# A change to a kernel

A Trainium2 kernel in Tile. Each change is traced through the code before it is run; then its result is given, and at the end why.

## The inputs

From the reference program:

~~~python
kernel_name = 'mk_seq_postln_d1_jaxref_r4_21fde0'
_drawn_inputs = setup_inputs
def setup_inputs(seed: int=0):
    np.random.seed(seed)
    _w = jnp.asarray
    def _L0_attn_setup():
        import jax, jax.numpy as jnp
        import numpy as np
        D_MODEL = 512
        NUM_HEADS = 16
        HEAD_DIM = D_MODEL // NUM_HEADS
        def _rotary(x, head_dim):
            T = x.shape[-2]
            pos = jnp.arange(T, dtype=jnp.float32)[:, None]
            dim = jnp.arange(head_dim // 2, dtype=jnp.float32)[None, :]
            angle = pos * (1.0 / jnp.power(10000.0, 2.0 * dim / head_dim))
            cos = jnp.cos(angle)
            sin = jnp.sin(angle)
            x1 = x[..., :head_dim // 2]
            x2 = x[..., head_dim // 2:]
            return jnp.concatenate([x1 * cos - x2 * sin, x2 * cos + x1 * sin], axis=-1)
        key = jax.random.key(seed)
        ks = jax.random.split(key, 9)
        B, T, D, H, HD = (2, 512, D_MODEL, NUM_HEADS, HEAD_DIM)
        s = 1.0 / np.sqrt(D)
        return {'x': jax.random.normal(ks[0], (B, T, D), jnp.float32), 'Wq': jax.random.normal(ks[1], (D, D), jnp.float32) * s, 'bq': jnp.zeros((D,), jnp.float32), 'Wk': jax.random.normal(ks[2], (D, HD), jnp.float32) * s, 'bk': jnp.zeros((HD,), jnp.float32), 'Wv': jax.random.normal(ks[3], (D, HD), jnp.float32) * s, 'bv': jnp.zeros((HD,), jnp.float32), 'Wo': jax.random.normal(ks[4], (D, D), jnp.float32) * s, 'bo': jnp.zeros((D,), jnp.float32)}
    _L0_attn_in = _L0_attn_setup()
    def _L0_ffn_setup():
        import jax, jax.numpy as jnp
        import numpy as np
        EPS = 1e-08
        def _quantize(w):
            gamma = jnp.mean(jnp.abs(w))
            return jnp.clip(jnp.round(w / (gamma + EPS)), -1.0, 1.0)
        def _bitlinear(x, w):
            return jnp.matmul(x, _quantize(w).T)
        key = jax.random.key(seed)
        k1, k2, k3, k4 = jax.random.split(key, 4)
        d, h = (512, 1408)
        x = jax.random.normal(k1, (4, 512, d), dtype=jnp.float32)
        w1 = jax.random.normal(k2, (h, d), dtype=jnp.float32)
        w2 = jax.random.normal(k3, (h, d), dtype=jnp.float32)
        w3 = jax.random.normal(k4, (d, h), dtype=jnp.float32)
        return {'x': x, 'w1': w1, 'w2': w2, 'w3': w3}
    _L0_ffn_in = _L0_ffn_setup()
    _d = {'L0_attn_x': _L0_attn_in['x'], 'L0_attn_Wq': _L0_attn_in['Wq'], 'L0_attn_bq': _L0_attn_in['bq'], 'L0_attn_Wk': _L0_attn_in['Wk'], 'L0_attn_bk': _L0_attn_in['bk'], 'L0_attn_Wv': _L0_attn_in['Wv'], 'L0_attn_bv': _L0_attn_in['bv'], 'L0_attn_Wo': _L0_attn_in['Wo'], 'L0_attn_bo': _L0_attn_in['bo'], 'L0_ffn_w1': _L0_ffn_in['w1'], 'L0_ffn_w2': _L0_ffn_in['w2'], 'L0_ffn_w3': _L0_ffn_in['w3']}
    _x0 = _d['L0_attn_x']
    _d['L0_attn_x'] = jax.random.normal(jax.random.fold_in(jax.random.key(seed), 1), (4, 512, 512), dtype=_x0.dtype)
    del _x0
    return _d
def setup_inputs(seed=0):
    import zlib
    import numpy as np
    out = dict(_drawn_inputs(seed))
    spreads = {'L0_attn_bq': (0.0, 0.553),
     'L0_attn_bk': (0.0, 0.764),
     'L0_attn_bv': (0.0, 0.1),
     'L0_attn_bo': (0.0, 0.1)}
    factors = {}
    for name, (base, spread) in spreads.items():
        noise = np.random.default_rng([zlib.crc32(name.encode()), seed]).standard_normal(out[name].shape)
        drawn = base * np.exp(spread * noise) if base else spread * noise
        out[name] = jnp.asarray(drawn.astype(out[name].dtype))
    for name, factor in factors.items():
        out[name] = (out[name] * factor).astype(out[name].dtype)
    return out
~~~

## The kernel

This version passes the check below.

~~~python
from contextlib import ExitStack
import concourse.bass as bass
import concourse.tile as tile
from concourse import mybir
from concourse.bass import ts
from concourse.masks import make_identity
from concourse._compat import with_exitstack
F32 = mybir.dt.float32
F32R = mybir.dt.float32r
BF16 = mybir.dt.bfloat16
AF = mybir.ActivationFunctionType
ALU = mybir.AluOpType
AX = mybir.AxisListType
PSUM = bass.MemoryType.PSUM
DRAM = bass.MemoryType.DRAM
P = 128
HD = 32
HALF = HD // 2
LN_EPS = 1e-5
Q_EPS = 1e-8
@with_exitstack
def postln_block(
    ctx: ExitStack,
    tc: tile.TileContext,
    x: bass.AP,
    xT: bass.AP,
    wq: bass.AP,
    bq: bass.AP,
    wkv: bass.AP,
    bkv: bass.AP,
    wo: bass.AP,
    bo: bass.AP,
    wf: bass.AP,
    cos: bass.AP,
    sin: bass.AP,
    out: bass.AP,
):
    nc = tc.nc
    B, T, D = x.shape
    NC = D // P
    NT = T // P
    NF = wf.shape[1]
    NG = P // HD
    SCALE = 1.0 / float(HD) ** 0.5
    W = 512
    const = ctx.enter_context(tc.tile_pool(name="const", bufs=1))
    small = ctx.enter_context(tc.tile_pool(name="small", bufs=2))
    work = ctx.enter_context(tc.tile_pool(name="work", bufs=2))
    xp = ctx.enter_context(tc.tile_pool(name="xp", bufs=9))
    t8 = ctx.enter_context(tc.tile_pool(name="t8", bufs=4))
    hp = ctx.enter_context(tc.tile_pool(name="hp", bufs=15))
    wp = ctx.enter_context(tc.tile_pool(name="wp", bufs=4))
    esp = ctx.enter_context(tc.tile_pool(name="esp", bufs=4))
    dram = ctx.enter_context(tc.tile_pool(name="dram", bufs=1, space=DRAM))
    ps_sc = ctx.enter_context(tc.tile_pool(name="ps_sc", bufs=2, space=PSUM))
    ps_acc = ctx.enter_context(tc.tile_pool(name="ps_acc", bufs=1, space=PSUM))
    ps_mm = ctx.enter_context(tc.tile_pool(name="ps_mm", bufs=2, space=PSUM))
    def mm(out, lhsT, rhs, start, stop):
        tc.keep_in_program_order(nc.tensor.matmul(out, lhsT=lhsT, rhs=rhs, start=start, stop=stop))
    def transpose(out, in_, identity):
        tc.keep_in_program_order(nc.tensor.transpose(out, in_, identity))
    ident = const.tile([P, P], F32, name="ident")
    make_identity(nc, ident)
    ones = const.tile([P, P], F32, name="ones")
    nc.gpsimd.memset(ones, 1.0)
    ones_r = const.tile([P, P], F32R, name="ones_r")
    nc.gpsimd.memset(ones_r.bitcast(F32), 1.0)
    eps_t = const.tile([P, 1], F32, name="eps_t")
    nc.gpsimd.memset(eps_t, LN_EPS)
    wkv_sb = const.tile([P, NC, P], F32, name="wkv_sb")
    wq_sb = const.tile([P, NC, D], F32, name="wq_sb")
    wo_sb = const.tile([P, NC, D], F32, name="wo_sb")
    bq_sb = const.tile([P, NC], F32, name="bq_sb")
    bkv_sb = const.tile([P, 1], F32, name="bkv_sb")
    bo_sb = const.tile([P, D], F32, name="bo_sb")
    cos_sb = const.tile([P, T], F32, name="cos_sb")
    sin_sb = const.tile([P, T], F32, name="sin_sb")
    def load_xT(b):
        t = t8.tile([P, NC, T], F32, tag="t8", name="xT")
        for c in range(NC):
            nc.sync.dma_start(out=t[:, c, :], in_=xT[b, :, c, :])
        return t
    nc.sync.dma_start(out=wkv_sb, in_=wkv.rearrange("(c p) m -> p c m", p=P))
    xTs = {0: load_xT(0)}
    nc.sync.dma_start(out=bkv_sb, in_=bkv)
    nc.sync.dma_start(out=bq_sb, in_=bq)
    nc.sync.dma_start(out=cos_sb, in_=cos)
    nc.sync.dma_start(out=sin_sb, in_=sin)
    for c in range(NC):
        nc.sync.dma_start(out=wq_sb[:, c, :], in_=wq[ts(c, P), :])
    kept = [[dram.tile([P, W], F32R, name=f"w{m}_{f}") for f in range(NF)] for m in range(3)]
    def quantized(m):
        part = small.tile([P, NF], F32, tag="part", name="part")
        raws = []
        for f in range(NF):
            raw = hp.tile([P, W], F32, tag="h", name="raw")
            nc.sync.dma_start(out=raw, in_=wf[m, f])
            junk = small.tile([P, W], BF16, tag="junk", name="junk", bufs=1)
            nc.scalar.activation(junk, raw, AF.Abs, accum_out=part[:, f : f + 1])
            raws.append(raw)
        yield
        row = small.tile([P, 1], F32, tag="row", name="row")
        nc.vector.tensor_reduce(row, part, AX.X, ALU.add)
        pg = ps_mm.tile([P, 1], F32, tag="mm", name="pg")
        mm(pg, ones, row, True, True)
        gamma = small.tile([P, 1], F32, tag="gamma", name="gamma")
        nc.vector.tensor_scalar(gamma, pg, 1.0 / (NF * W * P), Q_EPS, ALU.mult, ALU.add)
        hi = small.tile([P, 1], F32, tag="hi", name="hi")
        lo = small.tile([P, 1], F32, tag="lo", name="lo")
        nc.vector.tensor_scalar(hi, gamma, 0.5, None, ALU.mult)
        nc.vector.tensor_scalar(lo, gamma, -0.5, None, ALU.mult)
        yield
        for f, raw in enumerate(raws):
            neg = small.tile([P, W], BF16, tag="neg", name="neg")
            nc.vector.tensor_scalar(neg, raw, lo, None, ALU.is_lt)
            q = wp.tile([P, W], F32R, tag="q", name="q", bufs=2)
            nc.vector.scalar_tensor_tensor(q, raw, hi, neg, ALU.is_gt, ALU.subtract)
            nc.sync.dma_start(out=kept[m][f].bitcast(F32), in_=q.bitcast(F32))
            if f % 2:
                yield
    swap = [(i + HALF) % HD for i in range(HD)]
    class Batch:
        pass
    def project_in(b, s):
        if b not in xTs:
            xTs[b] = load_xT(b)
        xTb = xTs.pop(b)
        s.kT = work.tile([P, T], F32, tag="kT", name="kT")
        pk = ps_mm.tile([P, T], F32, tag="mm", name="pk")
        for c in range(NC):
            mm(pk, wkv_sb[:, c, :], xTb[:, c, :], c == 0, c == NC - 1)
        kv = work.tile([P, T], F32, tag="rot_a", name="kv")
        sw = work.tile([P, T], F32, tag="rot_b", name="sw")
        nc.scalar.activation(kv, pk, AF.Identity, bias=bkv_sb)
        yield
        n = P - HD
        cs = work.tile([P, T], F32, tag="rot_c", name="cs", bufs=1)
        nc.gpsimd.tensor_tensor(cs[0:n], kv[0:n], cos_sb[0:n], ALU.mult)
        nc.vector.stream_shuffle(sw[0:n], kv[0:n], swap)
        nc.vector.tensor_tensor(sw[0:n], sw[0:n], sin_sb[0:n], ALU.mult)
        nc.vector.tensor_tensor(s.kT[0:n], cs[0:n], sw[0:n], ALU.add)
        nc.vector.tensor_tensor(s.kT[n:P], cs[0:HD], sw[0:HD], ALU.add)
        s.qT = t8.tile([P, NC, T], F32, tag="t8", name="qT")
        s.q_ready = 0
        for c in range(NC):
            pq = ps_mm.tile([P, T], F32, tag="mm", name="pq")
            for d in range(NC):
                mm(pq, wq_sb[:, d, ts(c, P)], xTb[:, d, :], d == 0, d == NC - 1)
            r = work.tile([P, T], F32, tag="rot_a", name="r")
            w = work.tile([P, T], F32, tag="rot_b", name="w")
            nc.scalar.activation(r, pq, AF.Identity, bias=bq_sb[:, c : c + 1])
            nc.vector.stream_shuffle(w, r, swap)
            nc.gpsimd.tensor_tensor(r, r, cos_sb, ALU.mult)
            nc.vector.tensor_tensor(w, w, sin_sb, ALU.mult)
            nc.vector.tensor_tensor(s.qT[:, c, :], r, w, ALU.add)
            if c == 0:
                pv = ps_mm.tile([P, NT, HD], F32, tag="mm", name="pv")
                for t in range(NT):
                    transpose(pv[:, t, :], kv[n:P, ts(t, P)], ident[n:P, n:P])
                s.v = work.tile([P, NT, HD], F32, tag="v", name="v")
                nc.scalar.copy(s.v, pv)
            s.q_ready = c + 1
            yield
    def maxima(s):
        mx = work.tile([P, NC, NG, NT], F32, tag="mx", name="mx")
        s.negm = [None] * NC
        def spread(c):
            pm = ps_mm.tile([NG * NT, P], F32, tag="mm", name="pm")
            transpose(pm, mx[:, c].rearrange("p i t -> p (i t)"), ident)
            mH = small.tile([NG * NT, P], F32R, tag="mH", name="mH")
            mL = small.tile([NG * NT, P], F32R, tag="mL", name="mL")
            nc.scalar.mul(mH, pm, -1.0)
            nc.vector.scalar_tensor_tensor(mL, pm, -1.0, mH.bitcast(F32), ALU.mult, ALU.subtract)
            s.negm[c] = work.tile([P, T], F32R, tag="negm", name="negm", bufs=5)
            for i in range(NG):
                for n, m in enumerate((mH, mL)):
                    nc.sync.dma_start(
                        out=s.negm[c].bitcast(F32)[HD * i + n : HD * i + n + 1, :].rearrange(
                            "o (t k) -> o t k", k=P
                        ),
                        in_=m.bitcast(F32)[ts(i, NT), :],
                    )
        for c in range(NC):
            for t in range(NT):
                assert s.q_ready > c
                for j in range(2):
                    ps = ps_sc.tile([P, 2, T], F32, tag="sc", name="ps")
                    for i in range(2):
                        rows = ts(2 * j + i, HD)
                        mm(ps[:, i, :], s.qT[rows, c, ts(t, P)], s.kT[rows, :], True, True)
                    nc.vector.tensor_reduce(mx[:, c, 2 * j : 2 * j + 2, t], ps, AX.X, ALU.max)
                if t == 1 and c > 0:
                    spread(c - 1)
                yield
        s.spread_last = lambda: spread(NC - 1)
    def attend(s):
        s.ctxT = t8.tile([P, NC, T], F32, tag="t8", name="ctxT")
        acc, den = {}, {}
        def scores(c, t):
            pss = []
            for j in range(2):
                ps = ps_sc.tile([P, 2, T], F32, tag="sc", name="ps")
                pss.append(ps)
                for i in range(2):
                    rows = ts(2 * j + i, HD)
                    mm(ps[:, i, :], s.kT[rows, ts(t, P)], s.qT[rows, c, :], True, False)
            for j, ps in enumerate(pss):
                for i in range(2):
                    rows = slice(HD * (2 * j + i), HD * (2 * j + i) + 2)
                    mm(ps[:, i, :], ones_r[rows, :], s.negm[c][rows, :], False, True)
            es = []
            for ps in pss:
                e = esp.tile([P, 2, T], F32, tag="es", name="es")
                nc.scalar.activation(e, ps, AF.Exp, scale=SCALE)
                es.append(e)
            return es
        def weigh(c, t, es):
            if t == 0:
                acc[c] = ps_acc.tile([P, T], F32, tag="acc", name="acc")
                den[c] = ps_acc.tile([P, T], F32, tag="den", name="den")
            for a, left in ((acc[c], s.v[:, t, :]), (den[c], ones[:, 0:HD])):
                for i in range(NG):
                    mm(a[ts(i, HD), :], left, es[i // 2][:, i % 2, :], t == 0, t == NT - 1)
            if t == NT - 1:
                rden = work.tile([P, T], F32, tag="rden", name="rden")
                nc.scalar.copy(rden, den[c])
                nc.scalar.copy(s.ctxT[:, c, :], acc[c])
                nc.vector.reciprocal(rden, rden)
                nc.vector.tensor_tensor(s.ctxT[:, c, :], s.ctxT[:, c, :], rden, ALU.mult)
        last = None
        for c in range(NC):
            for t in range(NT):
                es = scores(c, t)
                if last is not None:
                    weigh(*last)
                last = (c, t, es)
                yield
        weigh(*last)
        yield
    def layernorm(hs, mv):
        rstd = small.tile([P, NT], F32, tag="rstd", name="rstd")
        nc.scalar.activation(rstd, mv[:, :, 1], AF.Sqrt, bias=eps_t)
        nc.vector.reciprocal(rstd, rstd)
        for t, h in enumerate(hs):
            nc.vector.tensor_scalar(
                h, h, mv[:, t, 0:1], rstd[:, t : t + 1], ALU.subtract, ALU.mult
            )
    def stats(h, mv, t):
        st = small.tile([P, 6], F32, tag="st", name="st", bufs=4)
        nc.vector.bn_stats(st, h)
        nc.vector.bn_aggr(mv[:, t, :], st)
    def project_out(b, s):
        s.x = []
        for t in range(NT):
            xt = xp.tile([P, D], F32, tag="x", name="xt")
            nc.sync.dma_start(out=xt, in_=x[b, ts(t, P), :])
            nc.gpsimd.tensor_tensor(xt, xt, bo_sb, ALU.add)
            s.x.append(xt)
        mv = small.tile([P, NT, 2], F32, tag="mv", name="mv")
        for t in range(NT):
            po = ps_mm.tile([P, D], F32, tag="mm", name="po")
            for c in range(NC):
                mm(po, s.ctxT[:, c, ts(t, P)], wo_sb[:, c, :], c == 0, c == NC - 1)
            nc.vector.tensor_tensor(s.x[t], s.x[t], po, ALU.add)
            stats(s.x[t], mv, t)
            if t == NT - 1:
                layernorm(s.x, mv)
            yield
    def split(head, tail, whole):
        nc.scalar.copy(head, whole)
        nc.vector.tensor_tensor(tail, whole, head.bitcast(F32), ALU.subtract)
    def feed_forward(b, s):
        y = [work.tile([P, NC, T], F32R, tag=f"y{i}", name=f"y{i}", bufs=1) for i in range(2)]
        for t in range(NT):
            pt = ps_mm.tile([P, NC, P], F32, tag="mm", name="pt")
            for c in range(NC):
                transpose(pt[:, c, :], s.x[t][:, ts(c, P)], ident)
            split(y[0][:, :, ts(t, P)], y[1][:, :, ts(t, P)], pt)
            yield
        mv = small.tile([P, NT, 2], F32, tag="mv2", name="mv2")
        half = (NF + 1) // 2
        for fs in (range(half), range(half, NF)):
            h = []
            for f in fs:
                ps = []
                for m in range(2):
                    w = wp.tile([P, NC, P], F32R, tag="wg", name="wg")
                    nc.sync.dma_start(
                        out=w.bitcast(F32).rearrange("p c m -> p (c m)"),
                        in_=kept[m][f].bitcast(F32),
                    )
                    g = ps_mm.tile([P, T], F32, tag="mm", name="gu")
                    for c in range(NC):
                        for i, part in enumerate(y):
                            mm(g, w[:, c, :], part[:, c, :], c == 0 and i == 0, c == NC - 1 and i == 1)
                    ps.append(g)
                    if m == 0:
                        th = work.tile([P, T], F32, tag="th", name="th")
                        nc.scalar.activation(th, g, AF.Tanh, scale=0.5)
                        yield
                hw = work.tile([P, T], F32, tag="hw", name="hw")
                nc.vector.scalar_tensor_tensor(hw, th, 1.0, ps[1], ALU.add, ALU.mult)
                parts = [hp.tile([P, T], F32R, tag="h", name=f"h{i}") for i in range(2)]
                split(*parts, hw)
                h.append(parts)
                yield
            w3 = []
            for f in fs:
                w = wp.tile([P, W], F32R, tag="wd", name="wd", bufs=7)
                nc.sync.dma_start(out=w.bitcast(F32), in_=kept[2][f].bitcast(F32))
                w3.append(w)
            for t in range(NT):
                po = ps_mm.tile([P, D], F32, tag="mm", name="po")
                for n, w in enumerate(w3):
                    for i in range(2):
                        mm(
                            po,
                            h[n][i][:, ts(t, P)],
                            w,
                            n == 0 and i == 0,
                            n == len(w3) - 1 and i == 1,
                        )
                nc.vector.scalar_tensor_tensor(s.x[t], po, 0.5, s.x[t], ALU.mult, ALU.add)
                if fs[0]:
                    stats(s.x[t], mv, t)
                    if t == NT - 1:
                        layernorm(s.x, mv)
                        for u in range(NT):
                            nc.sync.dma_start(out=out[b, ts(u, P), :], in_=s.x[u])
                yield
    def chain(*gens):
        for g in gens:
            yield from g
    def take(gen, n=1):
        for _ in range(n):
            next(gen, None)
    batches = [Batch() for _ in range(B)]
    weights = chain(*(quantized(m) for m in range(3)))
    first = project_in(0, batches[0])
    take(first, 3)
    take(weights)
    nc.sync.dma_start(out=wo_sb, in_=wo.rearrange("(c p) m -> p c m", p=P))
    nc.sync.dma_start(out=bo_sb, in_=bo.partition_broadcast(P))
    fill = chain(first, project_in(1, batches[1]))
    for b in range(B):
        s = batches[b]
        for n, _ in enumerate(maxima(s)):
            take(fill)
            if b == 0 and n > 3:
                take(weights)
        take(fill)
        s.spread_last()
        take(fill, 2)
        for _ in attend(s):
            take(fill)
            take(weights)
        take(fill)
        for _ in project_out(b, s):
            take(fill)
        if b + 1 < B:
            fill = chain(
                fill,
                *([project_in(b + 2, batches[b + 2])] if b + 2 < B else []),
                feed_forward(b, s),
            )
    for _ in chain(fill, feed_forward(B - 1, batches[B - 1])):
        pass
def kernel(
    L0_attn_x, L0_attn_Wq, L0_attn_bq, L0_attn_Wk, L0_attn_bk, L0_attn_Wv, L0_attn_bv,
    L0_attn_Wo, L0_attn_bo, L0_ffn_w1, L0_ffn_w2, L0_ffn_w3,
):
    import numpy as np
    import concourse.bacc as bacc
    from concourse.bass_utils import run_bass_kernel_spmd
    f32 = np.float32
    B, T, D = L0_attn_x.shape
    F = L0_ffn_w1.shape[0]
    NC, NF = D // P, F // P
    pos = np.arange(T, dtype=f32)[:, None]
    dim = np.arange(HALF, dtype=f32)[None, :]
    angle = pos * (f32(1.0) / np.power(f32(10000.0), f32(2.0) * dim / f32(HD)))
    c, s = np.cos(angle).T, np.sin(angle).T
    cos = np.tile(np.concatenate([c, c]), (P // HD, 1))
    sin = np.tile(np.concatenate([-s, s]), (P // HD, 1))
    def tiles(w):
        return np.asarray(w).reshape(NF, P, NC, P).transpose(0, 3, 2, 1).reshape(NF, P, D)
    wk, wv = np.asarray(L0_attn_Wk), np.asarray(L0_attn_Wv)
    bk, bv = np.asarray(L0_attn_bk), np.asarray(L0_attn_bv)
    ins = {
        "x": L0_attn_x,
        "xT": np.asarray(L0_attn_x).reshape(B, T, NC, P).transpose(0, 3, 2, 1),
        "wq": L0_attn_Wq,
        "bq": np.asarray(L0_attn_bq).reshape(-1, P).T,
        "wkv": np.concatenate([wk, wk, wk, wv], axis=1),
        "bkv": np.concatenate([bk, bk, bk, bv])[:, None],
        "wo": L0_attn_Wo,
        "bo": L0_attn_bo,
        "wf": np.stack(
            [tiles(L0_ffn_w1), tiles(L0_ffn_w2), np.asarray(L0_ffn_w3).T.reshape(NF, P, D)]
        ),
        "cos": cos,
        "sin": sin,
    }
    nc = bacc.Bacc("TRN2", target_bir_lowering=False, num_devices=1)
    arrays, args = {}, []
    for name, a in ins.items():
        a = np.ascontiguousarray(a)
        arrays[f"in_{name}"] = a
        args.append(
            nc.dram_tensor(f"in_{name}", a.shape, mybir.dt.from_np(a.dtype), kind="ExternalInput").ap()
        )
    args.append(nc.dram_tensor("out_0", L0_attn_x.shape, F32, kind="ExternalOutput").ap())
    with tile.TileContext(nc) as tc:
        postln_block(tc, *args)
    r = run_bass_kernel_spmd(nc, [arrays], core_ids=[0])
    return r.results[0]["out_0"]
~~~

## The check

Each version is built for the chip and then run in the instruction-level simulator with its race detector on. The run must end, and the outputs must be finite and agree with the reference within bounds. A version can fail by a data race, a semaphore race, a deadlock, NaN or inf, wrong values, a read of memory that it has not written, or a refusal by the build. The simulator fills memory that was never written with NaN and refuses most reads of bytes that still belong to an earlier tile. Tile gives a tile its slot at its first write; tiles of one tag take their slots in the order in which the code first writes them, while other ready work may be reordered; a deadlock over slots is found when the kernel is built.

## Change 1, to the kernel above

~~~diff
--- before.py
+++ after.py
@@ -46,11 +46,10 @@
     const = ctx.enter_context(tc.tile_pool(name="const", bufs=1))
     small = ctx.enter_context(tc.tile_pool(name="small", bufs=2))
     work = ctx.enter_context(tc.tile_pool(name="work", bufs=2))
-    xp = ctx.enter_context(tc.tile_pool(name="xp", bufs=9))
-    t8 = ctx.enter_context(tc.tile_pool(name="t8", bufs=4))
-    hp = ctx.enter_context(tc.tile_pool(name="hp", bufs=15))
+    xp = ctx.enter_context(tc.tile_pool(name="xp", bufs=8))
+    hp = ctx.enter_context(tc.tile_pool(name="hp", bufs=14))
     wp = ctx.enter_context(tc.tile_pool(name="wp", bufs=4))
-    esp = ctx.enter_context(tc.tile_pool(name="esp", bufs=4))
+    esp = ctx.enter_context(tc.tile_pool(name="esp", bufs=6))
     dram = ctx.enter_context(tc.tile_pool(name="dram", bufs=1, space=DRAM))
     ps_sc = ctx.enter_context(tc.tile_pool(name="ps_sc", bufs=2, space=PSUM))
     ps_acc = ctx.enter_context(tc.tile_pool(name="ps_acc", bufs=1, space=PSUM))
@@ -75,13 +74,15 @@
     bo_sb = const.tile([P, D], F32, name="bo_sb")
     cos_sb = const.tile([P, T], F32, name="cos_sb")
     sin_sb = const.tile([P, T], F32, name="sin_sb")
+    class Batch:
+        pass
+    batches = [Batch() for _ in range(B)]
     def load_xT(b):
-        t = t8.tile([P, NC, T], F32, tag="t8", name="xT")
+        batches[b].xT = work.tile([P, NC, T], F32, tag="xT", name="xT", bufs=1)
         for c in range(NC):
-            nc.sync.dma_start(out=t[:, c, :], in_=xT[b, :, c, :])
-        return t
+            nc.sync.dma_start(out=batches[b].xT[:, c, :], in_=xT[b, :, c, :])
     nc.sync.dma_start(out=wkv_sb, in_=wkv.rearrange("(c p) m -> p c m", p=P))
-    xTs = {0: load_xT(0)}
+    load_xT(0)
     nc.sync.dma_start(out=bkv_sb, in_=bkv)
     nc.sync.dma_start(out=bq_sb, in_=bq)
     nc.sync.dma_start(out=cos_sb, in_=cos)
@@ -109,50 +110,54 @@
         lo = small.tile([P, 1], F32, tag="lo", name="lo")
         nc.vector.tensor_scalar(hi, gamma, 0.5, None, ALU.mult)
         nc.vector.tensor_scalar(lo, gamma, -0.5, None, ALU.mult)
-        yield
         for f, raw in enumerate(raws):
+            if f % 2 == 0:
+                yield
             neg = small.tile([P, W], BF16, tag="neg", name="neg")
-            nc.vector.tensor_scalar(neg, raw, lo, None, ALU.is_lt)
-            q = wp.tile([P, W], F32R, tag="q", name="q", bufs=2)
+            (nc.gpsimd if m < 2 else nc.vector).tensor_scalar(neg, raw, lo, None, ALU.is_lt)
+            q = wp.tile([P, W], F32R, tag="wg", name="q")
             nc.vector.scalar_tensor_tensor(q, raw, hi, neg, ALU.is_gt, ALU.subtract)
             nc.sync.dma_start(out=kept[m][f].bitcast(F32), in_=q.bitcast(F32))
-            if f % 2:
-                yield
     swap = [(i + HALF) % HD for i in range(HD)]
-    class Batch:
-        pass
-    def project_in(b, s):
-        if b not in xTs:
-            xTs[b] = load_xT(b)
-        xTb = xTs.pop(b)
-        s.kT = work.tile([P, T], F32, tag="kT", name="kT")
+    def rotated(outs, src, bias, r, n, pool):
+        w = work.tile([P, T], F32, tag="rot_b", name="w")
+        a = work.tile([P, T], F32, tag="rot_c", name="a", bufs=1)
+        if pool:
+            nc.gpsimd.tensor_tensor(a[0:n], r[0:n], cos_sb[0:n], ALU.mult)
+        else:
+            nc.vector.scalar_tensor_tensor(a[0:n], src[0:n], bias[0:n], cos_sb[0:n], ALU.add, ALU.mult)
+        nc.vector.stream_shuffle(w[0:n], r[0:n], swap)
+        nc.vector.tensor_tensor(w[0:n], w[0:n], sin_sb[0:n], ALU.mult)
+        for out, rows in outs:
+            nc.vector.tensor_tensor(out, a[rows], w[rows], ALU.add)
+    def project_in(b):
+        s = batches[b]
+        n = P - HD
         pk = ps_mm.tile([P, T], F32, tag="mm", name="pk")
         for c in range(NC):
-            mm(pk, wkv_sb[:, c, :], xTb[:, c, :], c == 0, c == NC - 1)
+            mm(pk, wkv_sb[:, c, :], s.xT[:, c, :], c == 0, c == NC - 1)
+            if c == 1:
+                yield -1.8
         kv = work.tile([P, T], F32, tag="rot_a", name="kv")
-        sw = work.tile([P, T], F32, tag="rot_b", name="sw")
         nc.scalar.activation(kv, pk, AF.Identity, bias=bkv_sb)
-        yield
-        n = P - HD
-        cs = work.tile([P, T], F32, tag="rot_c", name="cs", bufs=1)
-        nc.gpsimd.tensor_tensor(cs[0:n], kv[0:n], cos_sb[0:n], ALU.mult)
-        nc.vector.stream_shuffle(sw[0:n], kv[0:n], swap)
-        nc.vector.tensor_tensor(sw[0:n], sw[0:n], sin_sb[0:n], ALU.mult)
-        nc.vector.tensor_tensor(s.kT[0:n], cs[0:n], sw[0:n], ALU.add)
-        nc.vector.tensor_tensor(s.kT[n:P], cs[0:HD], sw[0:HD], ALU.add)
-        s.qT = t8.tile([P, NC, T], F32, tag="t8", name="qT")
+        s.kT = work.tile([P, T], F32, tag="kT", name="kT")
+        rotated(
+            [(s.kT[0:n], slice(0, n)), (s.kT[n:P], slice(0, HD))], pk, bkv_sb, kv, n, b == 0
+        )
+        yield 1.8
+        s.qT = work.tile([P, NC, T], F32, tag="qT", name="qT")
         s.q_ready = 0
         for c in range(NC):
             pq = ps_mm.tile([P, T], F32, tag="mm", name="pq")
             for d in range(NC):
-                mm(pq, wq_sb[:, d, ts(c, P)], xTb[:, d, :], d == 0, d == NC - 1)
+                mm(pq, wq_sb[:, d, ts(c, P)], s.xT[:, d, :], d == 0, d == NC - 1)
+                if d == 1:
+                    yield -1.8
             r = work.tile([P, T], F32, tag="rot_a", name="r")
-            w = work.tile([P, T], F32, tag="rot_b", name="w")
             nc.scalar.activation(r, pq, AF.Identity, bias=bq_sb[:, c : c + 1])
-            nc.vector.stream_shuffle(w, r, swap)
-            nc.gpsimd.tensor_tensor(r, r, cos_sb, ALU.mult)
-            nc.vector.tensor_tensor(w, w, sin_sb, ALU.mult)
-            nc.vector.tensor_tensor(s.qT[:, c, :], r, w, ALU.add)
+            rotated(
+                [(s.qT[:, c, :], slice(0, P))], pq, bq_sb[:, c : c + 1], r, P, b == 0
+            )
             if c == 0:
                 pv = ps_mm.tile([P, NT, HD], F32, tag="mm", name="pv")
                 for t in range(NT):
@@ -160,83 +165,90 @@
                 s.v = work.tile([P, NT, HD], F32, tag="v", name="v")
                 nc.scalar.copy(s.v, pv)
             s.q_ready = c + 1
-            yield
-    def maxima(s):
-        mx = work.tile([P, NC, NG, NT], F32, tag="mx", name="mx")
-        s.negm = [None] * NC
-        def spread(c):
-            pm = ps_mm.tile([NG * NT, P], F32, tag="mm", name="pm")
-            transpose(pm, mx[:, c].rearrange("p i t -> p (i t)"), ident)
-            mH = small.tile([NG * NT, P], F32R, tag="mH", name="mH")
-            mL = small.tile([NG * NT, P], F32R, tag="mL", name="mL")
-            nc.scalar.mul(mH, pm, -1.0)
-            nc.vector.scalar_tensor_tensor(mL, pm, -1.0, mH.bitcast(F32), ALU.mult, ALU.subtract)
-            s.negm[c] = work.tile([P, T], F32R, tag="negm", name="negm", bufs=5)
+            yield 1.8
+        if b + 1 < B:
+            load_xT(b + 1)
+    def maxima(b, c, t):
+        s = batches[b]
+        assert s.q_ready > c
+        if t == 0:
+            s.mx[c] = small.tile([P, NG, NT], F32, tag="mx", name="mx")
+        for j in range(2):
+            ps = ps_sc.tile([P, 2, T], F32, tag="sc", name="ps")
+            for i in range(2):
+                rows = ts(2 * j + i, HD)
+                mm(ps[:, i, :], s.qT[rows, c, ts(t, P)], s.kT[rows, :], True, True)
+            nc.vector.tensor_reduce(s.mx[c][:, 2 * j : 2 * j + 2, t], ps, AX.X, ALU.max)
+    def spread(b, c):
+        s = batches[b]
+        pm = ps_mm.tile([NG * NT, P], F32, tag="mm", name="pm")
+        transpose(pm, s.mx[c].rearrange("p i t -> p (i t)"), ident)
+        mH = small.tile([NG * NT, P], F32R, tag="mH", name="mH")
+        mL = small.tile([NG * NT, P], F32R, tag="mL", name="mL")
+        nc.scalar.mul(mH, pm, -1.0)
+        nc.vector.scalar_tensor_tensor(mL, pm, -1.0, mH.bitcast(F32), ALU.mult, ALU.subtract)
+        s.negm[c] = work.tile([P, T], F32R, tag="negm", name="negm", bufs=3)
+        for n, m in enumerate((mH, mL)):
             for i in range(NG):
-                for n, m in enumerate((mH, mL)):
-                    nc.sync.dma_start(
-                        out=s.negm[c].bitcast(F32)[HD * i + n : HD * i + n + 1, :].rearrange(
-                            "o (t k) -> o t k", k=P
-                        ),
-                        in_=m.bitcast(F32)[ts(i, NT), :],
-                    )
-        for c in range(NC):
-            for t in range(NT):
-                assert s.q_ready > c
+                nc.sync.dma_start(
+                    out=s.negm[c].bitcast(F32)[HD * i + n : HD * i + n + 1, :].rearrange(
+                        "o (t k) -> o t k", k=P
+                    ),
+                    in_=m.bitcast(F32)[ts(i, NT), :],
+                )
+    def scores(b, c, t):
+        s = batches[b]
+        pss = []
+        for j in range(2):
+            ps = ps_sc.tile([P, 2, T], F32, tag="sc", name="ps")
+            pss.append(ps)
+            for i in range(2):
+                rows = ts(2 * j + i, HD)
+                mm(ps[:, i, :], s.kT[rows, ts(t, P)], s.qT[rows, c, :], True, False)
+        for j, ps in enumerate(pss):
+            for i in range(2):
+                rows = slice(HD * (2 * j + i), HD * (2 * j + i) + 2)
+                mm(ps[:, i, :], ones_r[rows, :], s.negm[c][rows, :], False, True)
+        es = []
+        for j, ps in enumerate(pss):
+            e = esp.tile([P, 2, T], F32, tag="es", name="es")
+            nc.scalar.activation(e, ps, AF.Exp, scale=SCALE)
+            es.append(e)
+        if b > 0:
+            if t == 0:
+                s.first = es
+            elif t == 1:
+                s.total = [work.tile([P, 2, T], F32, tag=f"total{j}", name="total", bufs=1) for j in range(2)]
                 for j in range(2):
-                    ps = ps_sc.tile([P, 2, T], F32, tag="sc", name="ps")
-                    for i in range(2):
-                        rows = ts(2 * j + i, HD)
-                        mm(ps[:, i, :], s.qT[rows, c, ts(t, P)], s.kT[rows, :], True, True)
-                    nc.vector.tensor_reduce(mx[:, c, 2 * j : 2 * j + 2, t], ps, AX.X, ALU.max)
-                if t == 1 and c > 0:
-                    spread(c - 1)
-                yield
-        s.spread_last = lambda: spread(NC - 1)
-    def attend(s):
-        s.ctxT = t8.tile([P, NC, T], F32, tag="t8", name="ctxT")
-        acc, den = {}, {}
-        def scores(c, t):
-            pss = []
-            for j in range(2):
-                ps = ps_sc.tile([P, 2, T], F32, tag="sc", name="ps")
-                pss.append(ps)
-                for i in range(2):
-                    rows = ts(2 * j + i, HD)
-                    mm(ps[:, i, :], s.kT[rows, ts(t, P)], s.qT[rows, c, :], True, False)
-            for j, ps in enumerate(pss):
-                for i in range(2):
-                    rows = slice(HD * (2 * j + i), HD * (2 * j + i) + 2)
-                    mm(ps[:, i, :], ones_r[rows, :], s.negm[c][rows, :], False, True)
-            es = []
-            for ps in pss:
-                e = esp.tile([P, 2, T], F32, tag="es", name="es")
-                nc.scalar.activation(e, ps, AF.Exp, scale=SCALE)
-                es.append(e)
-            return es
-        def weigh(c, t, es):
+                    nc.gpsimd.tensor_tensor(s.total[j], s.first[j], es[j], ALU.add)
+            else:
+                for j in range(2):
+                    nc.gpsimd.tensor_tensor(s.total[j], s.total[j], es[j], ALU.add)
+        return es
+    def columns(out, left, right, start, stop):
+        for i in range(NG):
+            mm(out[ts(i, HD), :], left, right[i // 2][:, i % 2, :], start, stop)
+    def weigh(b, c, t, es):
+        s = batches[b]
+        if t == 0:
+            s.acc = ps_acc.tile([P, T], F32, tag="acc", name="acc")
+            if c == 0:
+                s.ctxT = work.tile([P, NC, T], F32, tag="ctxT", name="ctxT", bufs=1)
+        columns(s.acc, s.v[:, t, :], es, t == 0, t == NT - 1)
+        if b == 0:
             if t == 0:
-                acc[c] = ps_acc.tile([P, T], F32, tag="acc", name="acc")
-                den[c] = ps_acc.tile([P, T], F32, tag="den", name="den")
-            for a, left in ((acc[c], s.v[:, t, :]), (den[c], ones[:, 0:HD])):
-                for i in range(NG):
-                    mm(a[ts(i, HD), :], left, es[i // 2][:, i % 2, :], t == 0, t == NT - 1)
-            if t == NT - 1:
-                rden = work.tile([P, T], F32, tag="rden", name="rden")
-                nc.scalar.copy(rden, den[c])
-                nc.scalar.copy(s.ctxT[:, c, :], acc[c])
-                nc.vector.reciprocal(rden, rden)
-                nc.vector.tensor_tensor(s.ctxT[:, c, :], s.ctxT[:, c, :], rden, ALU.mult)
-        last = None
-        for c in range(NC):
-            for t in range(NT):
-                es = scores(c, t)
-                if last is not None:
-                    weigh(*last)
-                last = (c, t, es)
-                yield
-        weigh(*last)
-        yield
+                s.den = ps_acc.tile([P, T], F32, tag="den", name="den")
+            columns(s.den, ones[:, 0:HD], es, t == 0, t == NT - 1)
+        if t == NT - 1:
+            nc.scalar.copy(s.ctxT[:, c, :], s.acc)
+    def normalize(b, c):
+        s = batches[b]
+        if b > 0:
+            s.den = ps_acc.tile([P, T], F32, tag="den", name="den")
+            columns(s.den, ones[:, 0:HD], s.total, True, True)
+        rden = work.tile([P, T], F32, tag="rden", name="rden", bufs=1)
+        nc.vector.reciprocal(rden, s.den)
+        nc.vector.tensor_tensor(s.ctxT[:, c, :], s.ctxT[:, c, :], rden, ALU.mult)
     def layernorm(hs, mv):
         rstd = small.tile([P, NT], F32, tag="rstd", name="rstd")
         nc.scalar.activation(rstd, mv[:, :, 1], AF.Sqrt, bias=eps_t)
@@ -249,34 +261,39 @@
         st = small.tile([P, 6], F32, tag="st", name="st", bufs=4)
         nc.vector.bn_stats(st, h)
         nc.vector.bn_aggr(mv[:, t, :], st)
-    def project_out(b, s):
-        s.x = []
+    def load_x(b):
+        batches[b].x = []
         for t in range(NT):
             xt = xp.tile([P, D], F32, tag="x", name="xt")
             nc.sync.dma_start(out=xt, in_=x[b, ts(t, P), :])
             nc.gpsimd.tensor_tensor(xt, xt, bo_sb, ALU.add)
-            s.x.append(xt)
+            batches[b].x.append(xt)
+    def project_out(b):
+        s = batches[b]
         mv = small.tile([P, NT, 2], F32, tag="mv", name="mv")
         for t in range(NT):
             po = ps_mm.tile([P, D], F32, tag="mm", name="po")
             for c in range(NC):
                 mm(po, s.ctxT[:, c, ts(t, P)], wo_sb[:, c, :], c == 0, c == NC - 1)
+                if c == 1:
+                    yield -1.8
             nc.vector.tensor_tensor(s.x[t], s.x[t], po, ALU.add)
             stats(s.x[t], mv, t)
             if t == NT - 1:
                 layernorm(s.x, mv)
-            yield
+            yield 1.8
     def split(head, tail, whole):
         nc.scalar.copy(head, whole)
         nc.vector.tensor_tensor(tail, whole, head.bitcast(F32), ALU.subtract)
-    def feed_forward(b, s):
+    def feed_forward(b):
+        s = batches[b]
         y = [work.tile([P, NC, T], F32R, tag=f"y{i}", name=f"y{i}", bufs=1) for i in range(2)]
         for t in range(NT):
             pt = ps_mm.tile([P, NC, P], F32, tag="mm", name="pt")
             for c in range(NC):
                 transpose(pt[:, c, :], s.x[t][:, ts(c, P)], ident)
             split(y[0][:, :, ts(t, P)], y[1][:, :, ts(t, P)], pt)
-            yield
+            yield 0.9
         mv = small.tile([P, NT, 2], F32, tag="mv2", name="mv2")
         half = (NF + 1) // 2
         for fs in (range(half), range(half, NF)):
@@ -297,16 +314,16 @@
                     if m == 0:
                         th = work.tile([P, T], F32, tag="th", name="th")
                         nc.scalar.activation(th, g, AF.Tanh, scale=0.5)
-                        yield
+                        yield 1.9
                 hw = work.tile([P, T], F32, tag="hw", name="hw")
                 nc.vector.scalar_tensor_tensor(hw, th, 1.0, ps[1], ALU.add, ALU.mult)
                 parts = [hp.tile([P, T], F32R, tag="h", name=f"h{i}") for i in range(2)]
                 split(*parts, hw)
                 h.append(parts)
-                yield
+                yield 1.9
             w3 = []
             for f in fs:
-                w = wp.tile([P, W], F32R, tag="wd", name="wd", bufs=7)
+                w = wp.tile([P, W], F32R, tag="wd", name="wd", bufs=6)
                 nc.sync.dma_start(out=w.bitcast(F32), in_=kept[2][f].bitcast(F32))
                 w3.append(w)
             for t in range(NT):
@@ -327,43 +344,103 @@
                         layernorm(s.x, mv)
                         for u in range(NT):
                             nc.sync.dma_start(out=out[b, ts(u, P), :], in_=s.x[u])
-                yield
+                yield 0.24 * 2 * len(w3)
     def chain(*gens):
         for g in gens:
             yield from g
-    def take(gen, n=1):
+    class Fill:
+        def __init__(self):
+            self.gens, self.first, self.due, self.open = [], [], 0.0, False
+        def add(self, gen):
+            self.gens.append(gen)
+        def add_first(self, gen):
+            self.first.append(gen)
+        def one(self):
+            if not self.open:
+                self.gens, self.first = self.first + self.gens, []
+            while self.gens:
+                length = next(self.gens[0], None)
+                if length is not None:
+                    self.open = length < 0
+                    return abs(length)
+                self.gens.pop(0)
+            return None
+        def draw(self, us):
+            self.due += us
+            while self.due > 0.9:
+                length = self.one()
+                if length is None:
+                    self.due = 0.0
+                    break
+                self.due -= length
+    weights = chain(*(quantized(m) for m in range(3)))
+    def quantize(n=1):
         for _ in range(n):
-            next(gen, None)
-    batches = [Batch() for _ in range(B)]
-    weights = chain(*(quantized(m) for m in range(3)))
-    first = project_in(0, batches[0])
-    take(first, 3)
-    take(weights)
+            next(weights, None)
+    for s in batches:
+        s.negm, s.mx = {}, {}
+    steps = [(b, c, t) for b in range(B) for c in range(NC) for t in range(NT)]
+    LEAD = 6
+    PER = NC * NT
+    fill = Fill()
+    fill.add(project_in(0))
+    while not getattr(batches[0], "q_ready", 0):
+        fill.one()
+    quantize()
     nc.sync.dma_start(out=wo_sb, in_=wo.rearrange("(c p) m -> p c m", p=P))
     nc.sync.dma_start(out=bo_sb, in_=bo.partition_broadcast(P))
-    fill = chain(first, project_in(1, batches[1]))
-    for b in range(B):
-        s = batches[b]
-        for n, _ in enumerate(maxima(s)):
-            take(fill)
-            if b == 0 and n > 3:
-                take(weights)
-        take(fill)
-        s.spread_last()
-        take(fill, 2)
-        for _ in attend(s):
-            take(fill)
-            take(weights)
-        take(fill)
-        for _ in project_out(b, s):
-            take(fill)
-        if b + 1 < B:
-            fill = chain(
-                fill,
-                *([project_in(b + 2, batches[b + 2])] if b + 2 < B else []),
-                feed_forward(b, s),
-            )
-    for _ in chain(fill, feed_forward(B - 1, batches[B - 1])):
+    fill.add(project_in(1))
+    def find_maxima(n):
+        if n >= len(steps):
+            return
+        b, c, t = steps[n]
+        while batches[b].q_ready <= c:
+            fill.one()
+        maxima(*steps[n])
+    for n in range(LEAD):
+        find_maxima(n)
+        fill.draw(1.8)
+        if n == NT:
+            spread(*steps[n - 1][:2])
+    def feed(b):
+        fill.add_first(project_out(b))
+        fill.add(feed_forward(b))
+    last = None
+    late = []
+    for n, (b, c, t) in enumerate(steps):
+        if n % PER == 0:
+            pace = 1.8 if b == 0 else (5.8 if b + 1 < B else 4.2)
+        es = scores(b, c, t)
+        if last is not None:
+            weigh(*last)
+        last = (b, c, t, es)
+        for when, do in list(late):
+            if n >= when:
+                do()
+                late.remove((when, do))
+        if t == NT - 1:
+            wait = 1 if b == 0 else 2
+            late.append((n + wait, lambda b=b, c=c: normalize(b, c)))
+            if c == NC - 1:
+                late.append((n + wait + 1, lambda b=b: feed(b)))
+        if c == NC // 2 and t == 0:
+            load_x(b)
+        fill.draw(0.4 * pace)
+        find_maxima(n + LEAD)
+        quantize()
+        fill.draw(0.6 * pace)
+        m = n + LEAD
+        if m % NT == 0 and m < len(steps) + 1:
+            spread(*steps[m - 1][:2])
+        if c == 0 and t == 0 and 0 < b < B - 1:
+            fill.add_first(project_in(b + 1))
+    weigh(*last)
+    fill.draw(4.0)
+    fill.draw(4.0)
+    for when, do in late:
+        fill.draw(4.0)
+        do()
+    while fill.one() is not None:
         pass
 def kernel(
     L0_attn_x, L0_attn_Wq, L0_attn_bq, L0_attn_Wk, L0_attn_bk, L0_attn_Wv, L0_attn_bv,
~~~

### Trace

1. The hunks, in order.
 - Pools: `xp` 9→8, `t8` (4×8 KiB) removed, `hp` 15→14, `esp` 4→6.
 - `load_xT`: writes `batches[b].xT`, tag `xT`, one slot.
 - `quantized`: yields moved, `neg` on gpsimd for m<2, `q` joins tag `wg`.
 - `project_in`: now uses `rotated`, with signed yields. `qT` has two slots, and `load_xT(b + 1)` runs at the end.
 - `maxima`, `spread`, `scores`, `weigh`, `normalize`: flat functions. `mx` is per c, `negm` has 3 slots, `total0/1` one each, `ctxT` one, `rden` one. `den` for b>0 comes from `s.total`.
 - `load_x`, `project_out`, `feed_forward`: take `b` only. `wd` 7→6.
 - Driver: `Fill`, `LEAD = 6`, `late`, pacing.

2. Space, in bytes per partition.
 - Removed: t8 32768, xp 2048, hp 2048, q 4096, wd 2048, negm 4096, rden 2048, mx 512 → 49664.
 - Added: esp 8192, xT 8192, qT 16384, ctxT 8192, total 8192, mx 128 → 49280.
 - The net is −384, below a kernel that builds. PSUM tags are unchanged: sc 2×2 banks, acc 1, den 1, mm 2, which makes 8.

3. Operands in `rotated`. For b>0 VectorE reads `src` in PSUM with `cos_sb` in SBUF, so one tensor comes from PSUM, as the Trainium skill's PSUM page permits. Gpsimd reads `r`, `raw`, `s.first` and `es`, all SBUF. `nc.vector.reciprocal(rden, s.den)` has a single PSUM input. Nothing here is refused.

4. Are `kept` tiles written before `feed_forward(0)` reads them? Per m there are 7 yields (one after the loads, then f = 0, 2, 4, 6, 8, 10), so 21 in all, and the 22nd call ends the generator. One call comes before the loop and one in each step, so the end is at n=20. `feed_forward(0)` sits behind `project_in(2)` and `project_out(0)`, and is drawn later than that (step 6). The read comes after.

5. Do `s.xT` and `q_ready` exist in time?
 - After `q_ready` becomes 1, `project_in(0)` has 6 units of 1.8 left, and `project_in(1)` has 10 (2 for kT, 2 for each of four c).
 - The lead draws give 10.8 and each batch 0 step gives 1.8, so 28.8 is spent near n=10. The next `one()` exhausts the generator and runs `load_xT(2)`. By n=16 the queue is empty and `self.due = 0.0`.
 - The first `batches[1].q_ready` read is at n=10 (`n + LEAD` = 16), after about 29 has been drawn, more than 10.8+3.6. The names exist.

6. Who frees the single `ctxT` slot, and when? `ctxT` is first written by `nc.scalar.copy(s.ctxT[:, c, :], s.acc)` at t=3. For batch 1 that is `weigh(1,0,3)`. Its scores are at n=19, so it is traced at n=20. The slot is held by batch 0's `ctxT` until the last matmul of `project_out(0)`. How far is that generator by then?
 - n=16: `fill.add_first(project_in(b + 1))` puts `project_in(2)` into `first`, after the draws of that step.
 - n=17: `feed(0)` (15 + 1 + 1) appends `project_out(0)` to `first`, behind it. `one()` then forms [project_in(2), project_out(0), feed_forward(0)].
 - Pace is 5.8. Steps 17 to 20 draw 23.2 in total. Units are taken while due > 0.9: 23.2 − 13×1.8 = −0.2, so 13 units.
 - Ten are `project_in(2)` and three belong to `project_out(0)`. `project_out(0)` has 8 units, so five are still untraced at the end of n=20: the second half of t=1, and t=2 and t=3. `find_maxima` forces none, since `batches[1].q_ready` is already 4.

7. What stands on TensorE before those five units? At n=21, ahead of its draws, `weigh(*last)` is `weigh(1,1,0)`. It makes a new `acc` tile from `ps_acc`, bufs=1, and its first write is `columns(s.acc, s.v[:, t, :], es, t == 0, ...)`. Every `mm` goes through `tc.keep_in_program_order`, so the later `project_out(0)` matmuls cannot pass it.

8. Follow the waits.
 - The new `acc` write needs the old `acc` released, which needs the ScalarE copy of `weigh(1,0,3)`.
 - That copy is the first write of batch 1's `ctxT` and needs the single `ctxT` slot.
 - That slot needs the `project_out(0)` matmuls for t=2 and t=3, which read `s.ctxT`.
 - Those matmuls stand behind the new `acc` write on the ordered TensorE stream.

 Could reordering break the cycle? Other engines may move, but the matmuls are pinned and both tags have one slot. The earlier code made `ctxT` in the four-slot `t8`, so this wait is new. The cycle is closed.

9. Is the same avoided at the first batch? `ctxT` of batch 0 takes an empty slot, so there is no wait. The cycle starts at the batch 0 to 1 boundary.

10. Does `normalize` read the right `total`? For b>0 with t=3 at step n, the entry is (n+2). At step n+2, `scores(b, c+1, 1)` runs first and rebinds `s.total = [work.tile(...)...]`. Only then does `late` call `normalize(b, c)`, whose `columns(s.den, ones[:, 0:HD], s.total, True, True)` sums the next c's first two key blocks. For c = 0 to 2 of batches 1 to 3 the denominator is therefore another head group's half sum: finite and wrong. At c=3 the batch differs and its own object is read. This fault would appear only if the kernel ran.

11. Other places. `negm` with 3 slots: at step n the spread for step n+6 touches the next c or the one after it, beside the one in use, so three are live. `esp` with 6 slots holds three steps; `s.first` is read at t=1. `hp` with 14 holds 11 raws, or 12 parts per half, and the raws are consumed by n=20. `xp` with 8 holds two batches; `feed_forward(0)` is near its end around n=39, and `project_out(2)` comes after n=50. No earlier failure arises here.

12. Weighing. The slot cycle of steps 6 to 8 follows from fixed trace order and is met while the kernel is built, on any schedule. The wrong denominators of step 10 are certain too, but need a run that completes. The forecast is a deadlock over the `ctxT` and `acc` slots, with wrong values second.

Verdict before the run: it deadlocks (chance of passing: 3 in 100).

### Result

The version deadlocked.

~~~text
DeadlockException: Deadlock detected!
Tile xt_2908 (needed by I-2909, InstDMACopy from kernel.py::268) is waiting for a slot of tag 'x' of pool 'xp' (bufs=8); all of that tag's slots are held by xt_1759, xt_1762, xt_1765, xt_1768, xt_826, xt_829, xt_832, xt_835.
Tile wd_2423 (needed by I-2424, InstDMACopy from kernel.py::327) is waiting for a slot of tag 'wd' (without tag= or offset=, a tile's tag is its name) of pool 'wp' (bufs=6); all of that tag's slots are held by wd_2032, wd_2034, wd_2036, wd_2038, wd_2040, wd_2042.
Tile wg_1809 (needed by I-1810, InstDMACopy from kernel.py::305) is waiting for a slot of tag 'wg' (without tag= or offset=, a tile's tag is its name) of pool 'wp' (bufs=4); all of that tag's slots are held by wg_1702, wg_1723, wg_1771, wg_1784.
Tile ctxT_1297 (needed by I-1505, InstTensorCopy from kernel.py::243) is waiting for a slot of tag 'ctxT' (without tag= or offset=, a tile's tag is its name) of pool 'work' (bufs=1); all of that tag's slots are held by ctxT_395.
Tile acc_1555 (needed by I-1556, InstMatmult from kernel.py::58) is waiting for a slot of tag 'acc' (without tag= or offset=, a tile's tag is its name) of pool 'ps_acc' (bufs=1); all of that tag's slots are held by acc_1296.
If the tiles on a line above must be live at the same time, raise bufs= for their tag or give some of them another tag.
  line 490, in kernel: with tile.TileContext(nc) as tc:
~~~

## Trying a fix

Steps 6 to 8 found this: ctxT_1297 at line 243 waits for ctxT_395, and acc_1555 for acc_1296. Therefore project_out(0) must be traced ahead of project_in(2), since a second ctxT does not fit. Step 10's rebound total is mended too, through wait.

~~~diff
--- before.py
+++ after.py
@@ -404,5 +404,5 @@
             spread(*steps[n - 1][:2])
     def feed(b):
-        fill.add_first(project_out(b))
+        fill.first.insert(0, project_out(b))
         fill.add(feed_forward(b))
     last = None
@@ -420,5 +420,5 @@
                 late.remove((when, do))
         if t == NT - 1:
-            wait = 1 if b == 0 else 2
+            wait = 1
             late.append((n + wait, lambda b=b, c=c: normalize(b, c)))
             if c == NC - 1:
~~~

feed(b) now runs at n = 16b + 17. The next acc is traced four steps later, after 23.2 or, for batch 3, 16.8 is drawn. Even starting from a due of about -2, that takes all eight units, which need more than 13.5. normalize now precedes the rebinding of s.total. Space is unchanged. The main risk is the x tag: ff(0) must end before project_out(2), with about 131 needed of 184 drawn. A fault hidden by the deadlock remains possible. Chance of passing: 84 in 100.

The patched version passed the check.

The run confirms that the build now orders everything and the values agree; no chip ran the patched version. The patch cures both faults, but no run tested either hunk alone. It gives up the head start of `project_in(b + 1)` and one step of slack before `normalize`. The formula n = 16b + 17 holds for batches 0 to 2 only: step 65 does not exist, so `feed(3)` runs from `late` after the loop. "must be traced ahead of project_in(2)" is too strong: `project_out(0)` need only end before the next `acc`, so draining it before `weigh(1,1,0)` would also serve.

## Why change 1 failed

The slot wait of a pinned matmul may not depend, directly or through other engines, on a matmul pinned behind it. The rule comes from the code, where `tc.keep_in_program_order` pins the matmuls, and from the message. Before the change two things protected these lines: the loop over `project_out(b, s)` ended before the next batch's `attend` began, and `ctxT` came from the four-slot `t8`.

Step 10 has its own rule: a name that is rebound for the next group must be read by all of its late readers before the rebinding.

On a chip. The build stops while the instructions are being ordered, so no program exists and nothing reaches a chip.

The trace in hindsight. Steps 6 to 8 decided it.

Step 11 is false where it says "the next c or the one after it, beside the one in use, so three are live". In the main loop the spread runs only when n leaves remainder 2 on division by 4, for `steps[n + 5]`. That is always the next group, so two are live. Its "12 parts per half" is right for the first half only: the second half has five values of f, so 10 parts. The 14 slots of `hp` suffice either way.

Step 10's fault stands in the code but was never run by itself. The patched version lacks it: `normalize` is now due one step after t=3, before `scores` rebinds `s.total`. The first result settles the doubt about reordering in step 8.

In the patched version the order still rests on the pacing: nothing in the code checks that `project_out(b)` has ended before the next batch's second `acc`.

To carry over. When a tile that spans a whole batch moves to a tag with one slot, find the first write of the next batch's tile. Then check that every pinned matmul reading the old tile is traced before any pinned matmul that waits on that write.
